# A change to a kernel

A Trainium2 kernel in raw Bass. Each change is traced through the code before it is run; then its result is given, and at the end why.

## The inputs

The reference program's inputs, by name, type and shape:

~~~text
r_bottom_mlp_out: float32 [2048, 128]
ids: int32 [2048, 27]
tbl_0: float32 [1000, 128]
tbl_1: float32 [12500, 128]
tbl_2: float32 [1000, 128]
tbl_3: float32 [1000, 128]
tbl_4: float32 [125000, 128]
tbl_5: float32 [1000, 128]
tbl_6: float32 [1250, 128]
tbl_7: float32 [1250, 128]
tbl_8: float32 [1000, 128]
tbl_9: float32 [1250, 128]
tbl_10: float32 [1000, 128]
tbl_11: float32 [12500, 128]
tbl_12: float32 [1000, 128]
tbl_13: float32 [12500, 128]
tbl_14: float32 [1000, 128]
tbl_15: float32 [1250, 128]
tbl_16: float32 [1250, 128]
tbl_17: float32 [1000, 128]
tbl_18: float32 [1000, 128]
tbl_19: float32 [12500, 128]
tbl_20: float32 [1250, 128]
tbl_21: float32 [1250, 128]
tbl_22: float32 [1250, 128]
tbl_23: float32 [12500, 128]
tbl_24: float32 [1000, 128]
tbl_25: float32 [1250, 128]
tbl_26: float32 [1000, 128]
W_top1: float32 [607, 512]
b_top1: float32 [512]
W_top2: float32 [512, 256]
b_top2: float32 [256]
W_top3: float32 [256, 1]
~~~

## The kernel

This version passes the check below. Parts that the changes do not touch are left out, as marked.

~~~python
import concourse.bass as bass
from concourse import mybir
from contextlib import ExitStack
BATCH, FEATURES, D = 2048, 27, 128
SMALL_VOCAB = 1000
ONEHOT_TABLES = 12
BLOCK, HALF, TILE = 512, 256, 128
BLOCKS, HALVES, TILES = BATCH // BLOCK, BATCH // HALF, BLOCK // TILE
FIRST, LAST, END = 0, BLOCKS - 1, HALVES - 1
PAD = 32
GROUP = 4
J = HALF // GROUP
PG = FEATURES - 1
PAIRS = FEATURES * PG // 2
CHUNK_AT = (0, 120, 231, 351)
CHUNKS = tuple(b - a for a, b in zip(CHUNK_AT, CHUNK_AT[1:]))
CHUNK = max(CHUNKS)
H1, H2 = 512, 256
HIGH, LOW = 0, 1
def is_at(i, h):
    return isinstance(i, int) and i == h
def slots(vocabs):
    onehot = [f for f in range(FEATURES) if vocabs[f] == SMALL_VOCAB][:ONEHOT_TABLES]
    gathered = [f for f in range(FEATURES) if f not in onehot]
    return gathered, onehot
def pair_rows(order):
    rows = []
    for f in range(1, FEATURES):
        for g in range(f):
            a, b = max(order[f], order[g]), min(order[f], order[g])
            rows.append(D + a * (a - 1) // 2 + b)
    return rows
def pair_reads():
    reads = []
    for n in range(PG):
        at = n * (n + 1) // 2
        c = [at < edge for edge in CHUNK_AT[1:]].index(True)
        cuts = (0, 16, n + 1) if n + 1 in (17, 19, 23) else (0, n + 1)
        for a, b in zip(cuts, cuts[1:]):
            reads.append((n, c, at - CHUNK_AT[c] + a, a, b))
    return reads
def dlrm_tower(nc, bottom, ids, ids_onehot, tables, w_bottom_a, w_pairs, w_bottom_b, b1, w2, b2, w3, scratch, out):
    fp32, fp32r, i32 = mybir.dt.float32, mybir.dt.float32r, mybir.dt.int32
    ALU = mybir.AluOpType
    ACT = mybir.ActivationFunctionType
    gathered, onehot = slots([t.shape[0] for t in tables])
    NG, NO = len(gathered), len(onehot)
    VB = 8
    VP = SMALL_VOCAB // VB
    VP_A = VP // 16 * 16
    FQ = 4
    TQ = (NG + FQ - 1) // FQ
    ID_SLOTS = 3
    HOT_SLOTS = 4
    assert TQ == 4 and VP <= 128 and NO > 9
    HOTS = NO * VB
    HOTS_INSIDE = HOTS - NO
    assert HOTS % HOT_SLOTS == 0
    order = [("hot", 0), ("hot", 1), ("hot", 2), ("hot", 3), ("rows", 0, 0), ("rows", 0, 1), ("hot", 4), ("rows", 0, 2),
             ("rows", 0, 3), ("hot", 5), ("one", 0, 0), ("hot", 6), ("one", 0, 1), ("hot", 7), ("two", 0),
             ("rows", 1, 0), ("rows", 1, 1), ("hot", 8), ("three", 0), ("rows", 1, 2), ("rows", 1, 3), ("hot", 9),
             ("rows", 2, 0), ("rows", 2, 1)] + [("hot", n) for n in range(10, NO - 1)] + [
             ("rows", 2, 2), ("rows", 2, 3), ("hot", NO - 1), ("gram", 0), ("one", 1, 0), ("gram", 1), ("one", 1, 1),
             ("gram", 2), ("two", 1), ("rows", 3, 0), ("rows", 3, 1), ("rows", 3, 2), ("rows", 3, 3), ("three", 1),
             ("gram", 3)]
    plan = [use for use in order if use[0] in ("hot", "rows")]
    BUILDS = len(plan)
    BUILD_BANKS, GRAM_BANKS = 2, 4
    banks = [use[1] % BUILD_BANKS if use[0] == "hot" else
             BUILD_BANKS + use[2] % GRAM_BANKS if use[1] < 3 else (use[2] + NO) % BUILD_BANKS for use in plan]
    def bank_slots(u):
        return range(u * FQ, min((u + 1) * FQ, NG))
    def nth(*use):
        return plan.index(use)
    def used_count(i, a):
        return HOTS_INSIDE * i + a - a // VB + 1
    JT = TILE // GROUP
    DUO = GROUP // 2
    STRIP = DUO * PAD
    GB = JT // 4
    TILE_GRAMS = 2
    GRAMS = TILE_GRAMS * TILES
    GM = STRIP + DUO * FEATURES - 1
    EB = JT // 2
    GR = (GROUP - 1) * PAD + PG
    RB = 4
    RG = (PG + RB - 1) // RB
    M1, M2 = H1 // 128, H2 // 128
    reads = pair_reads()
    SOME_READS = (0, 8, 19, len(reads))
    CHUNK_READS = [len([r for r in reads if r[1] == c]) for c in range(3)]
    DENSE = M1 + M2 + 1
    TAIL = RG + 3
    ctx = ExitStack()
    with ctx:
        def sb(name, shape, dt):
            return ctx.enter_context(nc.sbuf_tensor(name, shape, dt))
        def sem(name):
            return ctx.enter_context(nc.semaphore(name))
        def here():
            return (nc.sbuf_base + 31) // 32 * 32
        def over(name, shape, dt, at):
            return nc.alloc_sbuf_tensor_at(name, shape, dt, offset=at)
        WORD = 4
        embT_at = here()
        embT = sb("embT", [128, BLOCK, FEATURES], fp32)
        table_at = here()
        table = sb("table", [128, NO, 2, VB * D], fp32r)
        raw = [over(f"raw{q}", [128, VB * D], fp32, table_at + (2 * q + LOW) * VB * D * WORD) for q in range(NO)]
        hot_at = here()
        hot = sb("hot", [128, HOT_SLOTS, BLOCK], fp32r)
        botT_at = here()
        botT = sb("botT", [128, 2, HALF], fp32r)
        bot = over("bot", [128, HALF], fp32, botT_at + LOW * HALF * WORD)
        pairT_at = here()
        pairT = sb("pairT", [CHUNK, 2, 3, HALF], fp32r)
        pairX = over("pairX", [CHUNK, 3, HALF], fp32, pairT_at + LOW * 3 * HALF * WORD)
        h2 = over("h2", [128, M2, HALF], fp32, pairT_at)
        h1_at = here()
        h1 = sb("h1", [128, M1, HALF], fp32)
        y = over("y", [1, HALF], fp32, h1_at)
        gram_at = here()
        gram = sb("gram", [GM, DUO, PG, JT], fp32)
        gram_end = over("gram_end", [GR, PG, J], fp32, gram_at)
        w1b_more = over("w1b_more", [128, H1], fp32, gram_at)
# ... lines 126 to 134 left out
        b2s = sb("b2s", [128, M2], fp32)
        rows = sb("rows", [128, 2, NG * D], fp32)
        idx = sb("idx", [128, BATCH // TILE, FEATURES], i32)
        id_raw = sb("id_raw", [128, ID_SLOTS, BLOCK], i32)
        vocab_i = sb("vocab_i", [128, 1], i32)
        vocab = sb("vocab", [128, 1], fp32)
# ... lines 141 to 143 left out
        KIB = 1024
# ... lines 145 to 149 left out
        ps_build = [ctx.enter_context(nc.psum_tensor(f"ps_build{i}", [128, 512], fp32)) for i in range(BUILD_BANKS)]
        ps_gram = [ctx.enter_context(nc.psum_tensor(f"ps_gram{i}", [128, 1024], fp32)) for i in range(2)]
        ps_dense = [ctx.enter_context(nc.psum_tensor(f"ps_dense{i}", [128, 512], fp32)) for i in range(2)]
        consts_made = sem("consts_made")
        weights_in = sem("weights_in")
        idx_in = [sem(f"idx_in{s}") for s in range(2)]
        rows_in = [[sem(f"rows_in{t}_{u}") for u in range(TQ)] for t in range(2)]
        raw_in = [sem(f"raw_in{q}") for q in range(NO)]
        id_in = [sem(f"id_in{s}") for s in range(ID_SLOTS)]
        bot_in = sem("bot_in")
        gram_out = sem("gram_out")
        pairs_in = [sem(f"pairs_in{c}") for c in range(3)]
        table_high = sem("table_high")
        table_low = sem("table_low")
        w1b_added = sem("w1b_added")
        weights_high = sem("weights_high")
        weights_low = sem("weights_low")
        loads_begun = sem("loads_begun")
        gathers_begun = sem("gathers_begun")
        hot_made = sem("hot_made")
        hot_used = sem("hot_used")
        built = sem("built")
        emb_done = sem("emb_done")
        grammed = [sem(f"grammed{b}") for b in range(2)]
        gram_dve = sem("gram_dve")
        gram_act = sem("gram_act")
        densed = sem("densed")
        bot_high = sem("bot_high")
        bot_low = sem("bot_low")
# ... lines 179 to 195 left out
        WEIGHT_LOADS = 7
        TILE_OUT = 16 * GROUP
        def gram_piece(b):
            src = gram_banks[b][0:GM, 0:GB * DUO * PG].rearrange("p (g c) -> p c g", g=GB)
            return gram.rearrange("p k n j -> p (k n) j")[:, :, b * GB:(b + 1) * GB], src
        def end_piece(t, b):
            src = gram_banks[2 * t + b][0:GR, 0:EB * PG].rearrange("p (g n) -> p n g", n=PG)
            return gram_end[:, :, t * JT + b * EB:t * JT + (b + 1) * EB], src
        gram_banks = [b[:, h * 512:(h + 1) * 512] for b in ps_gram for h in (0, 1)]
        end_ring = gram_banks + ps_build
        def build_at(s):
            return (ps_build + gram_banks)[banks[s]]
        def dense_at(w):
            return ps_dense[w % 2]
        def end_at(w):
            return end_ring[w % len(end_ring)]
        def pack_pieces(u):
            for n in range(u * RB, min((u + 1) * RB, PG)):
                f = n + 1
                at = f * (f - 1) // 2
                src = end_at(u)[0:J, (n % RB) * 128:(n % RB + 1) * 128]
                yield packed[0:J, :, at:at + f], src.rearrange("p (k g) -> p k g", k=GROUP)[:, :, 0:f]
        block = ctx.enter_context(nc.Block())
        @block.sync
        def _(sp):
            def load_idx(s, t0, t1):
                src = ids.rearrange("(t p) f -> p t f", p=TILE)
                sp.dma_start(idx[:, t0:t1, :], src[:, t0:t1, :]).then_inc(idx_in[s], 16)
            def load_ids(at, n):
                src = ids_onehot[n:n + 1, bass.ds(at, BLOCK)]
                sp.dma_start(id_raw[:, n % ID_SLOTS, :], src.broadcast_to([128, BLOCK])).then_inc(id_in[n % ID_SLOTS], 16)
            def load_table(q):
                src = tables[onehot[q]].rearrange("(p v) d -> p (v d)", v=VB)
                sp.dma_start(raw[q][0:VP_A, :], src[0:VP_A, :]).then_inc(raw_in[q], 16)
                sp.dma_start(raw[q][VP_A:VP, :], src[VP_A:VP, :]).then_inc(raw_in[q], 16)
            def next_ids(i, at, n):
                h, m = (i, n - ID_SLOTS) if n >= ID_SLOTS else (i - 1, [m for m in range(NO) if m % ID_SLOTS == n][-1])
                sp.wait_ge(hot_made, HOTS * h + VB * (m + 1))
                sp.sem_inc(loads_begun, 1)
                load_ids(at, n)
            def dense_free(h):
                if not is_at(h, 0):
                    sp.wait_ge(densed, DENSE * (h - 1) + M1)
            def load_bottom(h, at):
                dense_free(h)
                sp.sem_inc(loads_begun, 1)
                sp.dma_start(bot[:, :], bottom[:, bass.ds(at, HALF)]).then_inc(bot_in, 16)
            def write_gram(i, t):
                sp.wait_ge(gram_dve, GRAMS * i + TILE_GRAMS * (t + 1))
                sp.wait_ge(gram_act, GRAMS * i + TILE_GRAMS * (t + 1))
                sp.sem_inc(loads_begun, 1)
                for k in range(GROUP):
                    row = k // DUO * STRIP + k % DUO * FEATURES
                    src = gram[row:row + PG, k % DUO, :, :].rearrange("p n j -> p (n j)")
                    sp.dma_start(scratch[t * GROUP + k, :, :, :].rearrange("r n j -> r (n j)"), src).then_inc(gram_out, 16)
            def read_pairs(i, half, part):
                if part == 0:
                    sp.wait_ge(gram_out, TILE_OUT * (TILES * i + 2 * half + 2))
                    sp.sem_inc(loads_begun, 1)
                src = scratch[half * 2 * GROUP:(half + 1) * 2 * GROUP, :, :, :].rearrange("g r n j -> r g n j")
                for s in range(SOME_READS[part], SOME_READS[part + 1]):
                    n, c, p, a, b = reads[s]
                    sp.dma_start(pairX[p:p + b - a, c, :].rearrange("p (g j) -> p g j", j=JT),
                                 src[a:b, :, n, :]).then_inc(pairs_in[c], 16)
            def store(h, at, src=y):
                sp.wait_ge(dense_act, (M2 + 1) * (h + 1))
                sp.sem_inc(loads_begun, 1)
                sp.dma_start(out[bass.ds(at, HALF), :].rearrange("b o -> o b"), src[:, :]).then_inc(out_done, 16)
            def one_block(i, at, more=True):
                a, b = 2 * i - 2, 2 * i - 1
                load_bottom(a, at - BLOCK)
                read_pairs(i - 1, 0, 0)
                next_ids(i, at, 3)
                read_pairs(i - 1, 0, 1)
                next_ids(i, at, 4)
                read_pairs(i - 1, 0, 2)
                for n in range(5, 9):
                    next_ids(i, at, n)
                load_bottom(b, at - HALF)
                read_pairs(i - 1, 1, 0)
                next_ids(i, at, 9)
                read_pairs(i - 1, 1, 1)
                for n in range(10, NO):
                    next_ids(i, at, n)
                read_pairs(i - 1, 1, 2)
                store(a, at - BLOCK)
                if more:
                    for n in range(ID_SLOTS):
                        next_ids(i + 1, at + BLOCK, n)
                    grams_out(i)
                    store(b, at - HALF)
                    write_gram(i, 3)
            def grams_out(i):
                for t in range(3):
                    write_gram(i, t)
            load_idx(0, 0, 1)
            load_ids(0, 0)
            load_table(0)
            load_ids(0, 1)
            load_table(1)
            load_ids(0, 2)
            for q in range(2, NO):
                load_table(q)
                if q == 3:
                    load_idx(1, 1, BATCH // TILE)
            for n in range(ID_SLOTS, NO):
                next_ids(0, 0, n)
            for n in range(ID_SLOTS):
                next_ids(1, BLOCK, n)
            grams_out(0)
            write_gram(0, 3)
            for i in range(1, LAST):
                one_block(i, i * BLOCK)
            one_block(LAST, LAST * BLOCK, False)
            write_gram(LAST, 0)
            write_gram(LAST, 1)
            sp.wait_ge(built, BUILDS * LAST + nth("hot", NO - 1) + 1)
            sp.sem_inc(loads_begun, 1)
            sp.dma_start(end_bot[:, :], bottom[:, END * HALF:(END + 1) * HALF]).then_inc(end_bot_in, 16)
            load_bottom(END - 1, (END - 1) * HALF)
            for part in range(3):
                read_pairs(LAST, 0, part)
            store(END - 2, (END - 2) * HALF)
            sp.wait_ge(end_act, M2 + 1)
            sp.sem_inc(loads_begun, 1)
            sp.dma_start(out[END * HALF:(END + 1) * HALF, :].rearrange("b o -> o b"), end_y[:, :]).then_inc(out_done, 16)
            store(END - 1, (END - 1) * HALF)
            sp.wait_ge(out_done, 16 * (END + 1))
        @block.gpsimd
        def _(pool):
            nc.gpsimd.iota(vocab_i[:, :], pattern=[[1, 1]], base=0, channel_multiplier=VB).then_inc(consts_made, 1)
            nc.gpsimd.memset(ident[:, :], 0.0).then_inc(consts_made, 1)
            pool.wait_ge(consts_made, 2)
            nc.gpsimd.affine_select(out=ident[:, :], in_=ident[:, :], compare_op=ALU.not_equal, fill=1.0, base=0,
                                    pattern=[[-1, 128]], channel_multiplier=1).then_inc(consts_made, 1)
            def gather(i, t):
                for u in range(TQ):
                    h, before = (i, t - 2) if t >= 2 else (i - 1, t + 2)
                    if h >= 0:
                        pool.wait_ge(built, BUILDS * h + nth("rows", before, u) + 1)
                    pool.sem_inc(gathers_begun, 1)
                    for s in bank_slots(u):
                        f = gathered[s]
                        nc.gpsimd.indirect_dma_start(
                            rows[:, t % 2, s * D:(s + 1) * D], None, tables[f],
                            bass.IndirectOffsetOnAxis(idx[:, TILES * i + t, f:f + 1], 0)).then_inc(rows_in[t % 2][u], 16)
            pool.wait_ge(idx_in[0], 16)
            gather(0, 0)
            pool.wait_ge(idx_in[1], 16)
            for t in range(1, TILES):
                gather(0, t)
            for i in range(1, BLOCKS):
                for t in range(TILES):
                    gather(i, t)
        @block.vector
        def _(dve):
            def low_part(dst, whole, high):
                return nc.vector.tensor_tensor(dst, whole, high.bitcast(fp32), ALU.subtract)
            def split_table(q):
                dve.wait_ge(table_high, q + 1)
                low_part(table[0:VP, q, LOW, :], raw[q][0:VP, :], table[0:VP, q, HIGH, :]).then_inc(table_low, 1)
            def make_hot(i, a):
                n, v = a // VB, a % VB
                s = n % ID_SLOTS
                shifted = id_raw[0:VP, s, :].bitcast(fp32)
                if v == 0:
                    per_block = len(range(s, NO, ID_SLOTS))
                    dve.wait_ge(id_in[s], 16 * (per_block * i + n // ID_SLOTS + 1))
                    nc.vector.tensor_scalar(shifted, id_raw[0:VP, s, :], vocab[0:VP, 0:1], None,
                                            ALU.subtract).then_inc(id_shifted, 1)
                    dve.wait_ge(id_shifted, NO * i + n + 1)
                if a >= HOT_SLOTS or not is_at(i, FIRST):
                    h, used = (i, a - HOT_SLOTS) if a >= HOT_SLOTS else (i - 1, a - HOT_SLOTS + HOTS)
                    if used % VB == VB - 1:
                        dve.wait_ge(built, BUILDS * h + nth("hot", used // VB) + 1)
                    else:
                        dve.wait_ge(hot_used, used_count(h, used))
                nc.vector.tensor_scalar(hot[0:VP, a % HOT_SLOTS, :], shifted, float(v), None,
                                        ALU.is_equal).then_inc(hot_made, 1)
            def empty_gram(i, t):
                if not (is_at(i, FIRST) and t == 0):
                    dve.wait_ge(gram_out, TILE_OUT * (TILES * i + t))
                for n in range(2):
                    dve.wait_ge(grammed[0], GRAMS * i + TILE_GRAMS * t + n + 1)
                    nc.vector.tensor_copy(*gram_piece(2 * n + 0)).then_inc(gram_dve, 1)
            def empty_end(t):
                if t == 0:
                    dve.wait_ge(gram_out, TILE_OUT * (TILES * LAST + 2))
                dve.wait_ge(grammed[0], GRAMS * LAST + 2 * TILE_GRAMS + t + 1)
                nc.vector.tensor_copy(*end_piece(t, 0)).then_inc(gram_dve, 1)
            def bottom_low(h):
                dve.wait_ge(bot_high, h + 1)
                low_part(botT[:, LOW, :], bot[:, :], botT[:, HIGH, :]).then_inc(bot_low, 1)
            def pairs_low(h):
                for c in range(3):
                    n = CHUNKS[c]
                    dve.wait_ge(pair_high, 3 * h + c + 1)
                    low_part(pairT[0:n, LOW, c, :], pairX[0:n, c, :], pairT[0:n, HIGH, c, :]).then_inc(pair_low, 1)
            def split_weights():
                dve.wait_ge(weights_in, 16 * WEIGHT_LOADS)
                nc.vector.tensor_tensor(w1b_raw[:, :], w1b_raw[:, :], w1b_more[:, :], ALU.add).then_inc(w1b_added, 1)
                dve.wait_ge(weights_high, 1)
                low_part(w1p[:, LOW, :, :], w1p_raw[:, :, :], w1p[:, HIGH, :, :]).then_inc(weights_low, 1)
                dve.wait_ge(weights_high, 2)
                low_part(w1b[:, LOW, :], w1b_raw[:, :], w1b[:, HIGH, :]).then_inc(weights_low, 1)
            def grams(i):
                empty_gram(i, 0)
                make_hot(i + 1, 0)
                make_hot(i + 1, 1)
                empty_gram(i, 1)
                make_hot(i + 1, 2)
                make_hot(i + 1, 3)
                empty_gram(i, 2)
                empty_gram(i, 3)
            def hots(i):
                for a in range(HOT_SLOTS, HOTS):
                    make_hot(i, a)
                    if a == VB * 5 - 1:
                        bottom_low(2 * i - 2)
                        pairs_low(2 * i - 2)
                    if a == VB * (NO - 1) - 1:
                        bottom_low(2 * i - 1)
                        pairs_low(2 * i - 1)
            dve.wait_ge(consts_made, 1)
            nc.vector.tensor_copy(vocab[:, :], vocab_i[:, :]).then_inc(dve_step, 1)
            dve.wait_ge(dve_step, 1)
            split_table(0)
            for n in range(NO):
                for v in range(VB):
                    make_hot(FIRST, n * VB + v)
                    if v == 3 and n + 1 < NO:
                        split_table(n + 1)
            split_weights()
            grams(FIRST)
            for i in range(1, LAST):
                hots(i)
                grams(i)
            hots(LAST)
            empty_gram(LAST, 0)
            empty_gram(LAST, 1)
            empty_end(0)
            dve.wait_ge(end_bot_high, 1)
            low_part(end_botT[:, LOW, :], end_bot[:, :], end_botT[:, HIGH, :]).then_inc(end_bot_low, 1)
            empty_end(1)
            for u in range(0, RG, 2):
                dve.wait_ge(end_densed, u + 1)
                for dst, src in pack_pieces(u):
                    last = nc.vector.tensor_copy(dst, src)
                last.then_inc(pack_dve, 1)
            for c in range(3):
                n = CHUNKS[c]
                dve.wait_ge(end_pair_high, c + 1)
                low_part(end_pairT[0:n, LOW, c, :], end_at(RG + c)[0:n, 0:HALF],
                         end_pairT[0:n, HIGH, c, :]).then_inc(end_pair_low, 1)
            bottom_low(END - 1)
            pairs_low(END - 1)
        @block.scalar
        def _(act):
            def load_weights():
                for dst, src in ((w1b_raw[:, :], w_bottom_a), (w1b_more[:, :], w_bottom_b),
                                 (w1p_raw[:, :, :], w_pairs.rearrange("(c p) h -> p c h", c=3)),
                                 (w2s[:, :, :], w2.rearrange("(c p) h -> p c h", p=128)),
                                 (w3s[:, :], w3), (b1s[:, :], b1), (b2s[:, :], b2)):
                    act.dma_start(dst, src).then_inc(weights_in, 16)
            def split_table(q):
                act.wait_ge(raw_in[q], 32)
                nc.scalar.copy(table[0:VP, q, HIGH, :], raw[q][0:VP, :]).then_inc(table_high, 1)
            def split_weights():
                act.wait_ge(weights_in, 16 * WEIGHT_LOADS)
                nc.scalar.copy(w1p[:, HIGH, :, :], w1p_raw[:, :, :]).then_inc(weights_high, 1)
                act.wait_ge(w1b_added, 1)
                nc.scalar.copy(w1b[:, HIGH, :], w1b_raw[:, :]).then_inc(weights_high, 1)
            def emb_hot(i, n):
                s = nth("hot", n)
                act.wait_ge(built, BUILDS * i + s + 1)
                nc.scalar.copy(embT[:, :, NG + n], build_at(s)[:, :]).then_inc(emb_done, 1)
            def emb_rows(i, t, u):
                s = nth("rows", t, u)
                n = len(bank_slots(u))
                act.wait_ge(built, BUILDS * i + s + 1)
                src = build_at(s)[:, 0:n * 128].rearrange("p (f b) -> p b f", f=n)
                nc.scalar.copy(embT[:, t * TILE:(t + 1) * TILE, u * FQ:u * FQ + n], src).then_inc(emb_done, 1)
            def empty_gram(i, t):
                if not (is_at(i, FIRST) and t == 0):
                    act.wait_ge(gram_out, TILE_OUT * (TILES * i + t))
                for n in range(2):
                    act.wait_ge(grammed[1], GRAMS * i + TILE_GRAMS * t + n + 1)
                    nc.scalar.copy(*gram_piece(2 * n + 1)).then_inc(gram_act, 1)
            def empty_end(t):
                if t == 0:
                    act.wait_ge(gram_out, TILE_OUT * (TILES * LAST + 2))
                act.wait_ge(grammed[1], GRAMS * LAST + 2 * TILE_GRAMS + t + 1)
                nc.scalar.copy(*end_piece(t, 1)).then_inc(gram_act, 1)
            def bottom_high(h):
                act.wait_ge(bot_in, 16 * (h + 1))
                nc.scalar.copy(botT[:, HIGH, :], bot[:, :]).then_inc(bot_high, 1)
            def pairs_high(h):
                for c in range(3):
                    n = CHUNKS[c]
                    act.wait_ge(pairs_in[c], 16 * CHUNK_READS[c] * (h + 1))
                    nc.scalar.copy(pairT[0:n, HIGH, c, :], pairX[0:n, c, :]).then_inc(pair_high, 1)
            def layer1(h, m):
                if m == 0 and not is_at(h, 0):
                    act.wait_ge(out_done, 16 * h)
                act.wait_ge(densed, DENSE * h + m + 1)
                nc.scalar.activation(h1[:, m, :], dense_at(m)[:, 0:HALF], ACT.Relu,
                                     bias=b1s[:, m:m + 1]).then_inc(h1_made, 1)
            def layer2(h, m):
                act.wait_ge(densed, DENSE * h + M1 + m + 1)
                nc.scalar.activation(h2[:, m, :], dense_at(M1 + m)[:, 0:HALF], ACT.Relu,
                                     bias=b2s[:, m:m + 1]).then_inc(dense_act, 1)
            def layer3(h):
                act.wait_ge(densed, DENSE * h + DENSE)
                bank = dense_at(M1 + M2)[0:1, 0:HALF]
                nc.scalar.copy(y[:, :].rearrange("p (t j k) -> p t k j", t=2, k=GROUP),
                               bank.rearrange("p (t k j) -> p t k j", t=2, k=GROUP)).then_inc(dense_act, 1)
            def one_block(i, dense):
                for use in order:
                    if use[0] == "hot":
                        emb_hot(i, use[1])
                        if is_at(i, FIRST):
                            if use[1] + 2 < NO:
                                split_table(use[1] + 2)
                            if use[1] == NO - 4:
                                load_weights()
                            if use[1] == NO - 1:
                                split_weights()
                        if dense and use[1] in (4, NO - 2):
                            h = 2 * i - 2 if use[1] == 4 else 2 * i - 1
                            bottom_high(h)
                            pairs_high(h)
                    elif use[0] == "rows":
                        emb_rows(i, use[1], use[2])
                    elif use[0] == "gram":
                        if is_at(i, LAST) and use[1] >= 2:
                            empty_end(use[1] - 2)
                        else:
                            empty_gram(i, use[1])
                    elif dense:
                        h = 2 * i - 2 + use[1]
                        if use[0] == "one":
                            layer1(h, 2 * use[2])
                            layer1(h, 2 * use[2] + 1)
                        elif use[0] == "two":
                            for m in range(M2):
                                layer2(h, m)
                        else:
                            layer3(h)
                    if is_at(i, LAST) and use == ("rows", 3, 3):
                        act.wait_ge(end_bot_in, 16)
                        nc.scalar.copy(end_botT[:, HIGH, :], end_bot[:, :]).then_inc(end_bot_high, 1)
            split_table(0)
            split_table(1)
            one_block(FIRST, False)
            for i in range(1, LAST):
                one_block(i, True)
            one_block(LAST, True)
            for u in range(1, RG, 2):
                act.wait_ge(end_densed, u + 1)
                for dst, src in pack_pieces(u):
                    last = nc.scalar.copy(dst, src)
                last.then_inc(pack_act, 1)
            for c in range(3):
# ... lines 559 to 580 left out
        def _(pe):
            def build_bank(i, s):
                same = [n for n in range(BUILDS) if banks[n] == banks[s]]
                if s > same[0]:
                    pe.wait_ge(emb_done, BUILDS * i + same[same.index(s) - 1] + 1)
                elif not is_at(i, FIRST):
                    pe.wait_ge(emb_done, BUILDS * (i - 1) + same[-1] + 1)
                    if banks[s] >= BUILD_BANKS:
                        pe.wait_ge(gram_dve, GRAMS * i)
                        pe.wait_ge(gram_act, GRAMS * i)
                return build_at(s)
            def dense_bank(h, w):
                if w < 2:
                    if not is_at(h, 0):
                        pe.wait_ge(dense_act, (M2 + 1) * h - w)
                elif w < 2 + M1:
                    pe.wait_ge(h1_made, M1 * h + w - 1)
                else:
                    pe.wait_ge(dense_act, (M2 + 1) * h + 1)
                return dense_at(w)
            def end_bank(w):
                freed = w - len(end_ring)
                if 0 <= freed < RG:
                    pe.wait_ge(pack_act if freed % 2 else pack_dve, freed // 2 + 1)
                elif RG <= freed < TAIL:
                    pe.wait_ge(end_pair_low, freed - RG + 1)
                elif freed >= TAIL:
                    pe.wait_ge(end_h1_made, freed - TAIL + 1)
                return end_at(w)
            def onehot_unit(i, n):
                bank = build_bank(i, nth("hot", n))
                if is_at(i, FIRST):
                    pe.wait_ge(table_low, n + 1)
                for v in range(VB):
                    a = n * VB + v
                    pe.wait_ge(hot_made, HOTS * i + a + 1)
                    for bits in (HIGH, LOW):
                        last = nc.tensor.matmul(bank[:, :], table[0:VP, n, bits, v * D:(v + 1) * D],
                                                hot[0:VP, a % HOT_SLOTS, :],
                                                start=(v == bits == 0), stop=(v == VB - 1 and bits == LOW))
                    last.then_inc(built if v == VB - 1 else hot_used, 1)
            def transpose_rows(i, t, u):
                bank = build_bank(i, nth("rows", t, u))
                pe.wait_ge(rows_in[t % 2][u], 16 * len(bank_slots(u)) * (2 * i + t // 2 + 1))
                for f, s in enumerate(bank_slots(u)):
                    last = nc.tensor.transpose(bank[:, f * 128:(f + 1) * 128], rows[:, t % 2, s * D:(s + 1) * D], ident[:, :])
                last.then_inc(built, 1)
            def built_before(i, t):
                pe.wait_ge(emb_done, BUILDS * i + (BUILDS if t == 3 else BUILDS - TQ))
            def pair_products(i, t):
                built_before(i, t)
                for b in range(4):
                    if t > 0:
                        pe.wait_ge(gram_act if b % 2 else gram_dve, GRAMS * i + TILE_GRAMS * (t - 1) + b // 2 + 1)
                    for g in range(GB):
                        for q in range(2):
                            at = t * TILE + (b * GB + g) * GROUP + q * DUO
                            x = embT[:, at:at + DUO, :]
                            last = nc.tensor.matmul(
# ... lines 640 to 643 left out
            def end_products(t):
                built_before(LAST, t + 2)
                if t == 0:
                    pe.wait_ge(gram_dve, GRAMS * LAST + 2 * TILE_GRAMS)
                    pe.wait_ge(gram_act, GRAMS * LAST + 2 * TILE_GRAMS)
                for b in range(2):
                    for g in range(EB):
# ... lines 651 to 656 left out
            def split_product(bank, w, x, first=False, end=False):
                for m, (a, b) in enumerate(((HIGH, HIGH), (HIGH, LOW), (LOW, HIGH))):
                    last = nc.tensor.matmul(bank, w(a), x(b), start=(first and m == 0), stop=(end and m == 2))
                return last
            def bottom_step(bank, x, m):
                split_product(bank, lambda a: w1b[:, a, m * 128:(m + 1) * 128], lambda b: x[:, b, :], first=True)
            def pairs_step(bank, x, m, c):
                n = CHUNKS[c]
                return split_product(bank, lambda a: w1p[0:n, a, c, m * 128:(m + 1) * 128], lambda b: x[0:n, b, c, :],
                                     end=(c == 2))
            def layer1(h, m):
                bank = dense_bank(h, m)[:, 0:HALF]
                if m == 0:
                    pe.wait_ge(bot_low, h + 1)
                if m == 0 and is_at(h, 0):
                    pe.wait_ge(weights_low, 2)
                bottom_step(bank, botT, m)
                for c in range(3):
                    if m == 0:
                        pe.wait_ge(pair_low, 3 * h + c + 1)
                    last = pairs_step(bank, pairT, m, c)
                last.then_inc(densed, 1)
            def layer2(h, m):
                bank = dense_bank(h, M1 + m)
                for c in range(M1):
                    if m == 0:
                        pe.wait_ge(h1_made, M1 * h + c + 1)
                    last = nc.tensor.matmul(bank[:, 0:HALF], w2s[:, c, m * 128:(m + 1) * 128], h1[:, c, :],
                                            start=(c == 0), stop=(c == M1 - 1))
                last.then_inc(densed, 1)
            def layer3(h):
                bank = dense_bank(h, M1 + M2)
                for c in range(M2):
                    pe.wait_ge(dense_act, (M2 + 1) * h + c + 1)
                    last = nc.tensor.matmul(bank[0:1, 0:HALF], w3s[:, c:c + 1], h2[:, c, :],
                                            start=(c == 0), stop=(c == M2 - 1))
                last.then_inc(densed, 1)
            def relayout():
                pe.wait_ge(gram_dve, GRAMS * LAST + 2 * TILE_GRAMS + 2)
                pe.wait_ge(gram_act, GRAMS * LAST + 2 * TILE_GRAMS + 2)
                for u in range(RG):
                    bank = end_bank(u)
                    for n in range(u * RB, min((u + 1) * RB, PG)):
                        last = nc.tensor.transpose(bank[0:J, (n % RB) * 128:(n % RB) * 128 + GR], gram_end[0:GR, n, :],
                                                   ident[0:GR, 0:GR])
                    last.then_inc(end_densed, 1)
            def pairs_back():
                pe.wait_ge(pack_dve, (RG + 1) // 2)
                pe.wait_ge(pack_act, RG // 2)
                for c in range(3):
                    bank = end_bank(RG + c)
                    for k in range(GROUP):
                        last = nc.tensor.transpose(bank[0:CHUNKS[c], k * J:(k + 1) * J],
                                                   packed[0:J, k, CHUNK_AT[c]:CHUNK_AT[c + 1]], ident[0:J, 0:J])
                    last.then_inc(end_densed, 1)
            def end_layer1():
                pe.wait_ge(end_bot_low, 1)
                for m in range(M1):
                    bottom_step(end_bank(TAIL + m)[:, 0:HALF], end_botT, m)
                for m in range(M1):
                    for c in range(3):
                        if m == 0:
                            pe.wait_ge(end_pair_low, c + 1)
                        last = pairs_step(end_at(TAIL + m)[:, 0:HALF], end_pairT, m, c)
                    last.then_inc(end_densed, 1)
            def end_layer2():
                for m in range(M2):
                    bank = end_bank(TAIL + M1 + m)
                    for c in range(M1):
                        if m == 0:
                            pe.wait_ge(end_h1_made, c + 1)
                        last = nc.tensor.matmul(bank[:, 0:HALF], w2s[:, c, m * 128:(m + 1) * 128], end_h1[:, c, :],
                                                start=(c == 0), stop=(c == M1 - 1))
                    last.then_inc(end_densed, 1)
            def end_layer3():
                bank = end_bank(TAIL + M1 + M2)
                for c in range(M2):
                    pe.wait_ge(end_act, c + 1)
                    last = nc.tensor.matmul(bank[0:1, 0:HALF], w3s[:, c:c + 1], end_h2[:, c, :],
                                            start=(c == 0), stop=(c == M2 - 1))
                last.then_inc(end_densed, 1)
            def one_block(i, dense):
                for use in order:
                    if use[0] == "hot":
                        onehot_unit(i, use[1])
                    elif use[0] == "rows":
                        transpose_rows(i, use[1], use[2])
                    elif use[0] == "gram":
                        if is_at(i, LAST) and use[1] >= 2:
                            end_products(use[1] - 2)
                        else:
                            pair_products(i, use[1])
                    elif dense:
                        h = 2 * i - 2 + use[1]
                        if use[0] == "one":
                            layer1(h, 2 * use[2])
                            layer1(h, 2 * use[2] + 1)
                        elif use[0] == "two":
                            for m in range(M2):
                                layer2(h, m)
                        else:
                            layer3(h)
# ... lines 759 to 761 left out
                nc.tensor.transpose(build_at(nth("rows", 0, short))[:, len(bank_slots(short)) * 128:512], ident[:, :],
                                    ident[:, :])
# ... lines 764 to 777 left out
def kernel(**inputs):
# ... lines 779 to 806 left out
    def operand(name, a):
        a = _np.ascontiguousarray(a)
        arrays[name + "_dram"] = a
        return nc.dram_tensor(name + "_dram", a.shape, _mybir.dt.from_np(a.dtype), kind="ExternalInput").ap()
# ... lines 811 to 813 left out
    args["scratch"] = nc.dram_tensor("gram_dram", (TILES * GROUP, PG, PG, TILE // GROUP), _mybir.dt.float32, kind="Internal").ap()
    args["out"] = nc.dram_tensor("y_dram", (BATCH, 1), _mybir.dt.float32, kind="ExternalOutput").ap()
# ... lines 816 to 819 left out
~~~

## The check

Each version is built for the chip and then run in the instruction-level simulator with its race detector on. The run must end, and the outputs must be finite and agree with the reference within bounds. A version can fail by a data race, a semaphore race, a deadlock, NaN or inf, wrong values, a read of memory that it has not written, or a refusal by the build. The simulator fills memory that was never written with NaN and refuses most reads of bytes that still belong to an earlier tile. The race detector takes semaphore waits and drains, with what follows from them, as order. Queue order serves between TensorE's matmuls and transposes, except in the row-tile case below; on another engine it does not order a compute instruction's write after an earlier compute instruction's read, whatever the distance. It also counts as data races, when nothing orders them, two engines on one PSUM bank and 32-partition quadrant, reads included; two matmuls from different row tiles of one tiling mode into one bank and quadrant; and two Pool instructions in which different Q7 cores both read or both write the same 16 partitions, the cores being counted from each operand's start partition. A wait on an engine's compute instruction covers its earlier compute instructions. Most reads of SBUF or PSUM bytes last written under another tensor's name are refused, padding included.

## Change 1, to the kernel above

~~~diff
--- before.py
+++ after.py
@@ -52,17 +52,19 @@
     TQ = (NG + FQ - 1) // FQ
     ID_SLOTS = 3
     HOT_SLOTS = 4
-    assert TQ == 4 and VP <= 128 and NO > 9
+    PIECES = 4
+    PIECE = BLOCK // PIECES
+    PER_SLOT = NO // ID_SLOTS
+    assert TQ == 4 and VP <= 128 and NO == 12
     HOTS = NO * VB
     HOTS_INSIDE = HOTS - NO
     assert HOTS % HOT_SLOTS == 0
     order = [("hot", 0), ("hot", 1), ("hot", 2), ("hot", 3), ("rows", 0, 0), ("rows", 0, 1), ("hot", 4), ("rows", 0, 2),
-             ("rows", 0, 3), ("hot", 5), ("one", 0, 0), ("hot", 6), ("one", 0, 1), ("hot", 7), ("two", 0),
-             ("rows", 1, 0), ("rows", 1, 1), ("hot", 8), ("three", 0), ("rows", 1, 2), ("rows", 1, 3), ("hot", 9),
-             ("rows", 2, 0), ("rows", 2, 1)] + [("hot", n) for n in range(10, NO - 1)] + [
-             ("rows", 2, 2), ("rows", 2, 3), ("hot", NO - 1), ("gram", 0), ("one", 1, 0), ("gram", 1), ("one", 1, 1),
-             ("gram", 2), ("two", 1), ("rows", 3, 0), ("rows", 3, 1), ("rows", 3, 2), ("rows", 3, 3), ("three", 1),
-             ("gram", 3)]
+             ("rows", 0, 3), ("hot", 5), ("hot", 6), ("hot", 7), ("rows", 1, 0), ("rows", 1, 1), ("hot", 8),
+             ("rows", 1, 2), ("rows", 1, 3), ("hot", 9), ("one", 0, 0), ("one", 0, 1), ("rows", 2, 0), ("rows", 2, 1),
+             ("hot", 10), ("two", 0), ("rows", 2, 2), ("rows", 2, 3), ("hot", 11), ("three", 0), ("rows", 3, 0),
+             ("gram", 0), ("rows", 3, 1), ("rows", 3, 2), ("gram", 1), ("rows", 3, 3), ("one", 1, 0), ("gram", 2),
+             ("one", 1, 1), ("gram", 3), ("two", 1), ("three", 1)]
     plan = [use for use in order if use[0] in ("hot", "rows")]
     BUILDS = len(plan)
     BUILD_BANKS, GRAM_BANKS = 2, 4
@@ -87,7 +89,7 @@
     RG = (PG + RB - 1) // RB
     M1, M2 = H1 // 128, H2 // 128
     reads = pair_reads()
-    SOME_READS = (0, 8, 19, len(reads))
+    READS = len(reads)
     CHUNK_READS = [len([r for r in reads if r[1] == c]) for c in range(3)]
     DENSE = M1 + M2 + 1
     TAIL = RG + 3
@@ -221,18 +223,28 @@
             def load_idx(s, t0, t1):
                 src = ids.rearrange("(t p) f -> p t f", p=TILE)
                 sp.dma_start(idx[:, t0:t1, :], src[:, t0:t1, :]).then_inc(idx_in[s], 16)
-            def load_ids(at, n):
-                src = ids_onehot[n:n + 1, bass.ds(at, BLOCK)]
+            def load_ids(n):
+                src = ids_onehot[n:n + 1, 0:BLOCK]
                 sp.dma_start(id_raw[:, n % ID_SLOTS, :], src.broadcast_to([128, BLOCK])).then_inc(id_in[n % ID_SLOTS], 16)
+            def load_id_piece(i, n, p):
+                if p == 0:
+                    ids_free(i, n)
+                src = ids_onehot[n:n + 1, i * BLOCK + p * PIECE:i * BLOCK + (p + 1) * PIECE]
+                dst = id_raw[:, n % ID_SLOTS, p * PIECE:(p + 1) * PIECE]
+                sp.dma_start(dst, src.broadcast_to([128, PIECE])).then_inc(id_in[n % ID_SLOTS], 16)
+            def pace(i, g):
+                t, s = g // NG + 1, g % NG
+                if t < TILES or i < LAST:
+                    u, use = s // FQ, 2 * i + t // 2
+                    sp.wait_ge(rows_in[t % 2][u], 16 * (len(bank_slots(u)) * use + s % FQ + 1))
             def load_table(q):
                 src = tables[onehot[q]].rearrange("(p v) d -> p (v d)", v=VB)
                 sp.dma_start(raw[q][0:VP_A, :], src[0:VP_A, :]).then_inc(raw_in[q], 16)
                 sp.dma_start(raw[q][VP_A:VP, :], src[VP_A:VP, :]).then_inc(raw_in[q], 16)
-            def next_ids(i, at, n):
+            def ids_free(i, n):
                 h, m = (i, n - ID_SLOTS) if n >= ID_SLOTS else (i - 1, [m for m in range(NO) if m % ID_SLOTS == n][-1])
                 sp.wait_ge(hot_made, HOTS * h + VB * (m + 1))
                 sp.sem_inc(loads_begun, 1)
-                load_ids(at, n)
             def dense_free(h):
                 if not is_at(h, 0):
                     sp.wait_ge(densed, DENSE * (h - 1) + M1)
@@ -248,73 +260,69 @@
                     row = k // DUO * STRIP + k % DUO * FEATURES
                     src = gram[row:row + PG, k % DUO, :, :].rearrange("p n j -> p (n j)")
                     sp.dma_start(scratch[t * GROUP + k, :, :, :].rearrange("r n j -> r (n j)"), src).then_inc(gram_out, 16)
-            def read_pairs(i, half, part):
-                if part == 0:
-                    sp.wait_ge(gram_out, TILE_OUT * (TILES * i + 2 * half + 2))
-                    sp.sem_inc(loads_begun, 1)
+            def pairs_written(i, half):
+                sp.wait_ge(gram_out, TILE_OUT * (TILES * i + 2 * half + 2))
+                sp.sem_inc(loads_begun, 1)
+            def read_pairs(half, s):
                 src = scratch[half * 2 * GROUP:(half + 1) * 2 * GROUP, :, :, :].rearrange("g r n j -> r g n j")
-                for s in range(SOME_READS[part], SOME_READS[part + 1]):
-                    n, c, p, a, b = reads[s]
-                    sp.dma_start(pairX[p:p + b - a, c, :].rearrange("p (g j) -> p g j", j=JT),
-                                 src[a:b, :, n, :]).then_inc(pairs_in[c], 16)
+                n, c, p, a, b = reads[s]
+                sp.dma_start(pairX[p:p + b - a, c, :].rearrange("p (g j) -> p g j", j=JT),
+                             src[a:b, :, n, :]).then_inc(pairs_in[c], 16)
             def store(h, at, src=y):
                 sp.wait_ge(dense_act, (M2 + 1) * (h + 1))
                 sp.sem_inc(loads_begun, 1)
                 sp.dma_start(out[bass.ds(at, HALF), :].rearrange("b o -> o b"), src[:, :]).then_inc(out_done, 16)
             def one_block(i, at, more=True):
                 a, b = 2 * i - 2, 2 * i - 1
+                later = [(n, p) for n in range(ID_SLOTS, NO) for p in range(PIECES)]
                 load_bottom(a, at - BLOCK)
-                read_pairs(i - 1, 0, 0)
-                next_ids(i, at, 3)
-                read_pairs(i - 1, 0, 1)
-                next_ids(i, at, 4)
-                read_pairs(i - 1, 0, 2)
-                for n in range(5, 9):
-                    next_ids(i, at, n)
+                pairs_written(i - 1, 0)
+                for s in range(READS):
+                    pace(i, 7 * s // 8)
+                    read_pairs(0, s)
+                    load_id_piece(i, *later[s])
+                for n, p in later[READS:]:
+                    load_id_piece(i, n, p)
                 load_bottom(b, at - HALF)
-                read_pairs(i - 1, 1, 0)
-                next_ids(i, at, 9)
-                read_pairs(i - 1, 1, 1)
-                for n in range(10, NO):
-                    next_ids(i, at, n)
-                read_pairs(i - 1, 1, 2)
+                pairs_written(i - 1, 1)
+                for s in range(READS):
+                    pace(i, 34 + 4 * s // 7)
+                    read_pairs(1, s)
                 store(a, at - BLOCK)
-                if more:
-                    for n in range(ID_SLOTS):
-                        next_ids(i + 1, at + BLOCK, n)
-                    grams_out(i)
-                    store(b, at - HALF)
-                    write_gram(i, 3)
-            def grams_out(i):
-                for t in range(3):
+                for t in range(TILES if more else 2):
                     write_gram(i, t)
+                    if more and t < ID_SLOTS:
+                        for p in range(PIECES):
+                            load_id_piece(i + 1, t, p)
             load_idx(0, 0, 1)
-            load_ids(0, 0)
+            load_ids(0)
             load_table(0)
-            load_ids(0, 1)
+            load_ids(1)
             load_table(1)
-            load_ids(0, 2)
+            load_ids(2)
             for q in range(2, NO):
                 load_table(q)
                 if q == 3:
                     load_idx(1, 1, BATCH // TILE)
             for n in range(ID_SLOTS, NO):
-                next_ids(0, 0, n)
-            for n in range(ID_SLOTS):
-                next_ids(1, BLOCK, n)
-            grams_out(0)
-            write_gram(0, 3)
+                ids_free(0, n)
+                load_ids(n)
+            for t in range(TILES):
+                if t < ID_SLOTS:
+                    for p in range(PIECES):
+                        load_id_piece(1, t, p)
+                write_gram(0, t)
             for i in range(1, LAST):
                 one_block(i, i * BLOCK)
+                store(2 * i - 1, i * BLOCK - HALF)
             one_block(LAST, LAST * BLOCK, False)
-            write_gram(LAST, 0)
-            write_gram(LAST, 1)
             sp.wait_ge(built, BUILDS * LAST + nth("hot", NO - 1) + 1)
             sp.sem_inc(loads_begun, 1)
             sp.dma_start(end_bot[:, :], bottom[:, END * HALF:(END + 1) * HALF]).then_inc(end_bot_in, 16)
             load_bottom(END - 1, (END - 1) * HALF)
-            for part in range(3):
-                read_pairs(LAST, 0, part)
+            pairs_written(LAST, 0)
+            for s in range(READS):
+                read_pairs(0, s)
             store(END - 2, (END - 2) * HALF)
             sp.wait_ge(end_act, M2 + 1)
             sp.sem_inc(loads_begun, 1)
@@ -359,8 +367,8 @@
                 s = n % ID_SLOTS
                 shifted = id_raw[0:VP, s, :].bitcast(fp32)
                 if v == 0:
-                    per_block = len(range(s, NO, ID_SLOTS))
-                    dve.wait_ge(id_in[s], 16 * (per_block * i + n // ID_SLOTS + 1))
+                    use = n // ID_SLOTS + 1
+                    dve.wait_ge(id_in[s], 16 * (use if i == FIRST else PER_SLOT + PIECES * (PER_SLOT * (i - 1) + use)))
                     nc.vector.tensor_scalar(shifted, id_raw[0:VP, s, :], vocab[0:VP, 0:1], None,
                                             ALU.subtract).then_inc(id_shifted, 1)
                     dve.wait_ge(id_shifted, NO * i + n + 1)
@@ -400,22 +408,22 @@
                 low_part(w1b[:, LOW, :], w1b_raw[:, :], w1b[:, HIGH, :]).then_inc(weights_low, 1)
             def grams(i):
                 empty_gram(i, 0)
+                if i > FIRST:
+                    bottom_low(2 * i - 1)
+                    pairs_low(2 * i - 1)
+                empty_gram(i, 1)
                 make_hot(i + 1, 0)
                 make_hot(i + 1, 1)
-                empty_gram(i, 1)
+                empty_gram(i, 2)
                 make_hot(i + 1, 2)
                 make_hot(i + 1, 3)
-                empty_gram(i, 2)
                 empty_gram(i, 3)
             def hots(i):
                 for a in range(HOT_SLOTS, HOTS):
                     make_hot(i, a)
-                    if a == VB * 5 - 1:
+                    if a == VB * 9 - 1:
                         bottom_low(2 * i - 2)
                         pairs_low(2 * i - 2)
-                    if a == VB * (NO - 1) - 1:
-                        bottom_low(2 * i - 1)
-                        pairs_low(2 * i - 1)
             dve.wait_ge(consts_made, 1)
             nc.vector.tensor_copy(vocab[:, :], vocab_i[:, :]).then_inc(dve_step, 1)
             dve.wait_ge(dve_step, 1)
@@ -432,6 +440,8 @@
                 grams(i)
             hots(LAST)
             empty_gram(LAST, 0)
+            bottom_low(2 * LAST - 1)
+            pairs_low(2 * LAST - 1)
             empty_gram(LAST, 1)
             empty_end(0)
             dve.wait_ge(end_bot_high, 1)
@@ -520,12 +530,12 @@
                                 load_weights()
                             if use[1] == NO - 1:
                                 split_weights()
-                        if dense and use[1] in (4, NO - 2):
-                            h = 2 * i - 2 if use[1] == 4 else 2 * i - 1
+                    elif use[0] == "rows":
+                        emb_rows(i, use[1], use[2])
+                        if dense and use[1:] in ((1, 1), (3, 2)):
+                            h = 2 * i - 2 + use[1] // 2
                             bottom_high(h)
                             pairs_high(h)
-                    elif use[0] == "rows":
-                        emb_rows(i, use[1], use[2])
                     elif use[0] == "gram":
                         if is_at(i, LAST) and use[1] >= 2:
                             empty_end(use[1] - 2)
@@ -541,7 +551,7 @@
                                 layer2(h, m)
                         else:
                             layer3(h)
-                    if is_at(i, LAST) and use == ("rows", 3, 3):
+                    if is_at(i, LAST) and use == ("one", 1, 1):
                         act.wait_ge(end_bot_in, 16)
                         nc.scalar.copy(end_botT[:, HIGH, :], end_bot[:, :]).then_inc(end_bot_high, 1)
             split_table(0)
~~~

### Trace

1. The diff, in order.
 - Constants: `PIECES` = 4, `PIECE` = 128, `PER_SLOT` = 4. `order` is rearranged, which moves PE/ACT order. `READS` replaces `SOME_READS`.
 - SP id loads: `load_ids(n)` for block 0, and `load_id_piece` for later blocks (`id_raw`, `id_in`). `next_ids` is cut down to `ids_free`.
 - SP `pace`: new waits on `rows_in`.
 - SP pair reads and `one_block`: `pairs_written`, `read_pairs(half, s)`, reordered stores, `write_gram` and id loads; prologue and tail follow.
 - DVE: new `id_in` thresholds; `bottom_low`/`pairs_low` moved in `grams`, `hots` and the tail.
 - ACT: `bottom_high`/`pairs_high` moved to after rows (1,1) and (3,2); the `end_botT` copy now follows `("one", 1, 1)`.

2. Counts. NO = 12 and NG = 15, so `bank_slots` has lengths 4, 4, 4, 3. `pair_reads` gives 26 + 3 = 29, so `READS` = 29. `later` has 9·4 = 36 entries, so `later[s]` stays in range, and `later[28]` is (10, 0).

3. Does the new `order` break `built_before` or the banks? The plan still ends with rows 3,0 to 3,3, so `BUILDS - TQ` covers every hot and rows 0 to 2. Gram 0 follows rows (3,0); rows 3 use `(use[2] + NO) % BUILD_BANKS`, the two build banks, so no rows tile is left in the gram banks. Gram 3 waits for all BUILDS. The next block's first rows build in a gram bank waits on `gram_dve` and `gram_act` at GRAMS·i. Closed by `build_bank`.

4. `id_in` thresholds. Block 0 gives each slot four single loads, 64. At i = 1, n = 0 the wait is 16·(4 + 4·1) = 128, which is 64 plus four pieces. At i = 3, n = 11 it is 16·(4 + 4·(8 + 4)) = 832, the full total. Could the next use's pieces fill the count? `ids_free` waits for `hot_made` of all eight hots of the slot's previous id row, which follow the DVE wait. Only the full count is awaited, so four concurrent pieces are harmless.

5. First-half liveness. ACT stops after rows (1,1) until all 29 reads land. SP's largest id piece inside that loop is (10,0), needing hot 7 made, which comes ahead of that stop in both DVE and PE work. Pace goes to g = 7·28//8 = 24, so t = 2, s = 9, u = 2; gather (i,2,2) needs rows (i,0,2) built, again before the stop. DVE makes hots through a = 71 before `bottom_low`; hot 8 uses ids loaded earlier. After the reads, n = 11 needs hot 8 made, also ahead of that low split. No cycle.

6. Second-half liveness. `load_bottom(b)` waits for layer 1 of a, which needs nothing from later SP work. Pace runs from g = 34 (t = 3, s = 4) to g = 50 (t = 4, s = 5). For t = 4 the gather is (i+1, 0), u ≤ 1, needing rows (i,2,1) built; PE builds that before `("one", 1, 0)`. DVE does `empty_gram(i, 0)`, the low split of b, then `empty_gram(i, 1)`; ACT does gram 0, the high split of b, then gram 1. These agree.

7. Gram and scratch. `write_gram(i, 0)` follows `store(a)`, whose `dense_act` wait puts the first-half reads behind it. Tiles 2 and 3 of scratch are read by the second half; `write_gram(i, 2)` waits for `gram_act` of gram 2, and ACT reached it after waiting on all `pairs_in` of b. The ids of (i+1, 0) are issued between `write_gram` 0 and 1, before DVE needs them after gram 1. No overwrite is left open.

8. pairX and h2. Second-half reads overwrite LOW only after `densed` for layer 1 of a. `pairs_high(b)` overwrites h2 in HIGH after ACT's own `layer3(a)` waited on `densed`. For y over h1, `layer1` still waits for `out_done`, and `store(a)` precedes the point needing it. The last block's end copy waits for `end_bot_in`, whose load needs only hot 11 built and two gram writes already possible. `end_products` and `pair_products` are partly left out, but nothing here rests on their missing lines.

9. Now `pace`: `sp.wait_ge(rows_in[t % 2][u], 16 * (len(bank_slots(u)) * use + s % FQ + 1))`. The writers are the gathers: `for s in bank_slots(u)` issues three or four indirect DMAs, each `.then_inc(rows_in[t % 2][u], 16)`, with no wait between them. Can one awaited value be reached by different increments?

10. First trip: i = 1, s = 0, g = 0, giving t = 1, u = 0, use = 2. The wait is `rows_in[1][0] >= 16 * (4 * 2 + 1)` = 144. Two earlier uses gave 128. Gather (1,1) then issues slots 0, 1, 2, 3 back to back, taking the count to 192. The value 144 can be reached by whichever of four outstanding DMAs finishes first. The next reads, s = 1 and s = 2 (g = 0 and 1), wait for 144 and 160, again intermediate.

11. Does the Pool queue order those completions? The Trainium skill's DMA page says that two DMAs through one engine are not ordered and that nothing orders the 16 engines against each other. It also warns that when DMAs in flight share a semaphore, a later one's engine increments can fill an earlier one's count. So 144 does not identify the slot-0 gather.

12. Is an intermediate wait already present in the old code? PE's `transpose_rows` waits for `16 * len(bank_slots(u)) * (...)`, a full total. `raw_in` waits 32 of 32, `weights_in` all seven, `pairs_in` all of a chunk, and `gram_out` whole tiles, with successive tiles chained through the gram waits. Engine semaphores such as `hot_made` are raised in order by one engine. `pace` is the first wait for part of a group of concurrent DMAs.

13. Does it matter that the wait protects no data? SP uses it only to delay its own later DMAs; no bytes of `rows` are read there, so no data race or wrong value follows. The check nonetheless names a wait that different increments can meet as a fault in itself. At a full bank (s % FQ = 3, or slot 14) the wait is determinate, because the next use waits on `built` after PE saw the full count. Most trips are not at a full bank: at g = 24, s = 9, the wait is for two of four.

14. Weighing. Ids, banks, scratch, pair buffers and liveness close. The `pace` wait of block 1's first pair read is met first, and on every schedule four unordered gathers raise that semaphore with nothing chaining them. The forecast is a semaphore race on `rows_in`. What remains open is whether the detector treats gathers on one Pool queue as ordered increments, in which case the version would pass.

Verdict before the run: it fails with a semaphore race (chance of passing: 25 in 100).

### Result

The version failed with a semaphore race.

~~~text
SemaphoreRace: SP (I-186) waits for semaphore $108 rows_in1_0 >= 144, which can be met by Pool (I-1150) (incremented it to 144) and also by Pool (I-1159) (incremented it to 192): on hardware the wait may pass after either.
~~~

## Trying a fix

Step 10 found this: SP (I-186) is the first `pace` wait on `rows_in1_0` >= 144, 128 plus one gather; Pool (I-1150) raises it to 144, (I-1159) to 192, with nothing ordering them. The wait must count a whole bank, in both halves, which this one formula supplies.

~~~diff
--- before.py
+++ after.py
@@ -237,5 +237,5 @@
                 if t < TILES or i < LAST:
                     u, use = s // FQ, 2 * i + t // 2
-                    sp.wait_ge(rows_in[t % 2][u], 16 * (len(bank_slots(u)) * use + s % FQ + 1))
+                    sp.wait_ge(rows_in[t % 2][u], 16 * len(bank_slots(u)) * (use + 1))
             def load_table(q):
                 src = tables[onehot[q]].rearrange("(p v) d -> p (v d)", v=VB)
~~~

Each `pace` wait now counts every gather of its bank, 192 at first. The bank's next gathers follow `built`, which PE raises after the same full count, so later increments come after the counted ones. Liveness is unchanged: one `built` wait admits a whole bank, and g = 24 and g = 50 keep their banks. The risk is a second fault in the reordered loads or tail, whose aliases are partly left out, though the printed waits close. Chance of passing: 80 in 100.

The patched version passed the check.

The run confirms that a whole-bank wait removes the race with the loads and tail as reordered; the patched version was not run on a chip. It cures the fault. "The wait must count a whole bank" is too strong: one semaphore per gather would keep the old steps. What is given up is pacing inside a bank: trips with one bank now wait for one value, and a partial bank no longer lets a pair read go.

## Why change 1 failed

The rule that decides the case is the check's: a wait that different increments can meet, with no order between them, is a semaphore race. The Trainium skill's DMA page gives the reason, since nothing orders DMAs across the 16 engines. Before the change, the waits on `rows_in` were those of `transpose_rows`, for full totals, and the next gathers followed `built`.

On a chip (not run) only the moment at which SP passes a `pace` wait would shift, and with it the issue of the pair reads, the id pieces and SP's later loads and stores. SP reads no `rows` bytes after the wait, and PE still waits for full totals. Only the checker objects.

The trace in hindsight. The forecast was right, and steps 9 to 11 decided it. Step 12 rightly found that the older waits ask for full totals, and step 13 that a full-bank wait is determinate, which is what the patched version uses. The result settles the doubt left in step 14: the detector does not take gathers on one Pool queue as ordered increments. Steps 3 to 8, on banks, ids and liveness, agree with the pass of the patched version, in the simulator only. Recounted: 29 reads, 36 later pieces, 832, g = 24 and g = 50.

To carry over. When a change adds a wait on a semaphore that several outstanding DMAs raise, check that the value is the full total of the group, and that the group's next DMAs start only after that total was seen; to follow progress inside the group, one way is to give the DMAs semaphores of their own, or waits that order one after another.
